# A change to a kernel

A Trainium2 kernel in raw Bass. Each change is traced through the code before it is run; then its result is given, and at the end why.

## The inputs

From the reference program:

~~~python
kernel_name = 'mk_prb_d2_jaxref_r8_78e25d'
~~~

The reference program's inputs, by name, type and shape:

~~~text
L0_attn_x: float32 [8, 256, 256]
L0_attn_Wq: float32 [256, 256]
L0_attn_Wk: float32 [256, 256]
L0_attn_Wv: float32 [256, 256]
L0_attn_Wo: float32 [256, 256]
L0_ffn_gate_w: float32 [8, 256]
L0_ffn_shared_wg: float32 [352, 256]
L0_ffn_shared_wu: float32 [352, 256]
L0_ffn_shared_wd: float32 [256, 352]
L0_ffn_exp_wg: float32 [8, 176, 256]
L0_ffn_exp_wu: float32 [8, 176, 256]
L0_ffn_exp_wd: float32 [8, 256, 176]
L1_attn_W_d_q: float32 [85, 256]
L1_attn_b_d_q: float32 [85]
L1_attn_q_norm_g: float32 [85]
L1_attn_q_norm_b: float32 [85]
L1_attn_W_u_q: float32 [256, 85]
L1_attn_b_u_q: float32 [256]
L1_attn_W_d_kv: float32 [136, 256]
L1_attn_b_d_kv: float32 [136]
L1_attn_kv_norm_g: float32 [128]
L1_attn_kv_norm_b: float32 [128]
L1_attn_W_u_kv: float32 [384, 128]
L1_attn_b_u_kv: float32 [384]
L1_attn_W_o: float32 [256, 256]
L1_attn_b_o: float32 [256]
L1_ffn_gate_W_packed: int32 [2048, 128]
L1_ffn_gate_scales: float32 [2048, 8]
L1_ffn_up_W_packed: int32 [2048, 128]
L1_ffn_up_scales: float32 [2048, 8]
L1_ffn_down_W_packed: int32 [256, 1024]
L1_ffn_down_scales: float32 [256, 64]
~~~

## The kernel

This version passes the check below. Parts that the changes do not touch are left out, as marked.

~~~python
from contextlib import ExitStack
import concourse.bass as bass
from concourse import mybir
F32 = mybir.dt.float32
F32R = mybir.dt.float32r
BF16 = mybir.dt.bfloat16
F16 = mybir.dt.float16
I32 = mybir.dt.int32
U16 = mybir.dt.uint16
U32 = mybir.dt.uint32
ALU = mybir.AluOpType
ACT = mybir.ActivationFunctionType
AX = mybir.AxisListType
P = 128
D = 256
KD = D // P
BATCHES, SEQ = 8, 256
TOKENS = BATCHES * SEQ
NT = 512
G = TOKENS // NT
# ... lines 21 to 25 left out
HALVES, HG = 2, 2
TT = HG * NT // P
TILES = 23
# ... lines 29 to 34 left out
DENOM = float(D) ** 0.5 / SEQ
MLP = 2048
T1 = MLP // P
H, DH, DN, DR = 16, 16, 8, 8
# ... lines 39 to 41 left out
SLOT = 6 * DH
MASKED = -1e30
Q_SLOTS = ((0, 1, 4), (2, 3), (5,))
K_SLOTS = ((0, 2, 5), (1, 3), (4,))
FILLS = (0, 1, 4, 5, 6, 7, 2, 3, 8, 9, 10, 11)
D_QR = D_Q + DR
C_BK, C_BQ, C_COS, C_SIN = 4, 6, 10, 12
COLS = 14
O_QKV = 3 * KD * D
O_O = 0
O_SG = O_O + KD * D
O_SU = O_SG + KD * SH_FF
O_SD = O_SU + KD * SU_W
O_E = O_SD + T0 * D
W0_COLS = O_E + N_EXP * E_COLS
PIECES0 = [(0, 896), (896, O_SD), (O_SD, O_E)] + [(O_E + e * E_COLS, O_E + (e + 1) * E_COLS) for e in range(N_EXP)]
R_MASK = P
R_DESC = R_MASK + N_EXP * TT
R_START = R_DESC + N_EXP
R_COLS = R_START + 24
ROUTE_STEPS = 31
ROUND = float(2 ** 23 + P - 1)
W4_BLOCK = 6 * 512
W4_LOADS = ((8, 12, 18), (12, 18, 21), (18, 24, 23))
A_DN = 0
A_UQ = A_DN + KD * 256
A_UKV = A_UQ + D
A_O = A_UKV + 2 * D
WA_COLS = A_O + KD * D
# ... lines 71 to 77 stand in the diff
F4_UNIT = 2.0 ** 14
W4_AT = dict(zip((8, 10, 12, 14, 16, 18, 20, 22, 24, 26, 30, 32, 34, 36, 38, 40, 42, 44), range(6, 2 * NQ)))
W4_ORDER = (6, 7, 8, 0, 1, 9, 10, 11, 4, 5, 2, 3)
IN_PLACE = 4
NP = 6
NE = 4
def transformer_blocks(nc, xT, xtok, w0, wa, turn_w, biasc, biasv, cols, spread_c, bo, ones_c, ident_c, identb_c,
                       mask_c, ones_rows, route_c, qs4, x1s, w4s, xs0, xs1, ys0, ys1, out):
    ctx = ExitStack()
    with ctx:
        def sb(name, shape, dt, where=ctx):
            return where.enter_context(nc.sbuf_tensor(name, shape, dt))
        def sem(name):
            return ctx.enter_context(nc.semaphore(name))
        wh = sb("wh", [P, W0_COLS], F32R)
        wl = sb("wl", [P, W0_COLS], F32R)
        ct = ExitStack()
        tok = sb("tok", [P, 3, 4, D], F32, ct)
        lgt0 = sb("lgt0", [P, NT], F32, ct)
        ct.close()
        ah = sb("ah", [P, WA_COLS], F32R)
        al = sb("al", [P, WA_COLS], F32R)
        x = sb("x", [P, 2, KD, NT], F32)
        ones = sb("ones", [P, P], F32)
        epsb = sb("epsb", [P, 1], F32)
        identf = sb("identf", [P, P], F32)
        slot = sb("slot", [P, HALVES, 2, TT], I32)
# ... lines 105 to 113 left out
        yl = sb("yl", [P, KD, SEQ], F32R, cy)
# ... lines 115 to 129 left out
        ce.close()
        ex = sb("ex", [P, 2, NT], F32)
        c0 = ExitStack()
        cl = ExitStack()
        late = sb("late", [P, 2 * O_QKV], F32, cl)
        cl.close()
        wqh = sb("wqh", [P, O_QKV], F32R, c0)
        wql = sb("wql", [P, O_QKV], F32R, c0)
        unit = sb("unit", [P, 1], F32, c0)
        rc = sb("rc", [P, R_COLS], F32, c0)
        bx = sb("bx", [P, 4, 6], F32, c0)
        mvx = sb("mvx", [P, G, 4, 2], F32, c0)
        sdx = sb("sdx", [P, G + 1, 4], F32, c0)
        rsx = sb("rsx", [P, G, 4], F32, c0)
        pick = sb("pick", [P, 2, N_EXP * TT], F32, c0)
        best = sb("best", [P, 2, TT], F32, c0)
        total = sb("total", [P, 2, TT], F32, c0)
        sizes = sb("sizes", [P, N_EXP], F32, c0)
        place_f = sb("place_f", [P, 2, TT], F32, c0)
        xn = sb("xn", [P, 4, D], F32, c0)
        lgt1 = sb("lgt1", [P, NT], F32, c0)
        cv = ExitStack()
        hth = sb("hth", [P, 2, D], F32R, cv)
        htl = sb("htl", [P, 2, D], F32R, cv)
        cv.close()
        vs = sb("vs", [P, 2, NT], F32, c0)
# ... lines 156 to 165 stand in the diff
        c0.close()
        c1 = ctx
        bc = sb("bc", [P, C_W], F32, c1)
        bv = sb("bv", [P, D], F32, c1)
        gb = sb("gb", [P, COLS], F32, c1)
        bqc = sb("bqc", [P, 2, KD], F32, c1)
        bout = sb("bout", [P, KD], F32, c1)
        spreadf = sb("spreadf", [P, P], F32, c1)
        ident = sb("ident", [P, P], BF16, c1)
        maskq = sb("maskq", [P, P], BF16, c1)
        maskk = sb("maskk", [P, P], BF16, c1)
        ys = sb("ys", [P, 8, DH + 1], F32, c1)
        yr = sb("yr", [P, 8], F32, c1)
        bst = sb("bst", [P, 4, 6], F32, c1)
        mv = sb("mv", [P, 4, 2], F32, c1)
        cstd = sb("cstd", [P, 4], F32, c1)
        crs = sb("crs", [P, 4], F32, c1)
        v3 = sb("v3", [P, 2, H, 3, DH + 1], BF16, c1)
        qT = sb("qT", [P, H, SEQ], BF16, c1)
        kT = sb("kT", [P, H, SEQ], BF16, c1)
        mx = sb("mx", [P, 2, H], F32, c1)
        nm = sb("nm", [P, 2, 2, H], BF16, c1)
        mT = sb("mT", [P, SEQ], BF16, c1)
        spread = sb("spread", [P, P], F32R, c1)
        c2 = ExitStack()
        std1 = sb("std1", [P, NT], F32, c2)
        c2.close()
        cth = sb("cth", [P, 2, SEQ], F32R, c1)
        ctl = sb("ctl", [P, 2, SEQ], F32R, c1)
        yh = ctl
        qp = sb("qp", [P, 3, KD, SEQ], BF16, c1)
        kp = sb("kp", [P, 3, KD, SEQ], BF16, c1)
        ph = sb("ph", [P, NP, NT], F16)
# ... lines 199 to 202 left out
        qf = flat(sq)[:, 0:KD * SEQ].rearrange("p (m t) -> p m t", m=KD)
# ... lines 204 to 208 left out
        ring = [ctx.enter_context(nc.psum_tensor(f"ring{i}", [P, NT], F32)) for i in range(4)]
        pm = ctx.enter_context(nc.psum_tensor("pm", [P, NT], F32))
        pv = ctx.enter_context(nc.psum_tensor("pv", [P, NT], F32))
# ... lines 212 to 219 left out
        s_wlo = [sem(f"weights_split{i}") for i in range(2)]
# ... lines 221 to 247 left out
        s_bits, s_sclh, s_scll, s_code, s_w4 = map(
            sem, ("bit_steps", "scales_hi", "scales_split", "codes", "w4_parts"))
# ... lines 250 to 258 left out
        s_s, s_mx, s_nm, s_mtr, s_mT = map(sem, ("score_bank", "score_max", "max_split", "max_turned", "max_in"))
# ... lines 260 to 262 left out
        s_sT, s_e, s_y, s_yst, s_yn = map(
# ... lines 264 to 350 left out
        def staged(n):
            if n < EARLY:
                return stage[:, n % NS, 0:pieces[n][0].shape[1]]
            half = WA_COLS // 2
            return (late[:, 8 * D:8 * D + half], xc[:, :, :].rearrange("p k t -> p (k t)")[:, 0:half],
                    sq[:, :, :].rearrange("p k t -> p (k t)")[:, 0:3 * D])[n - EARLY]
        lo_of = {0: [0, 2, 4, 6, 8, 10, 14], 1: [1, 3, 5, 7, 9, 11, 12, 13]}
        def w0k(off, width, k, a, b):
            return slice(off + k * width + a, off + k * width + b)
# ... lines 360 to 371 left out
        def step_of(unit):
            return 2 * W4_ORDER.index(unit // 2) + unit % 2
        STORES = NQ - IN_PLACE
        def gate_up_at(t, half, k):
            return t // 4 * W4_BLOCK + (KD * half + k) * QW + t % 4 * P
        def second_gate(t):
            return t in (9, 15)
        def down_at(t):
            return t // 4 * W4_BLOCK + (2 * KD + t % 2) * QW + t % 4 // 2 * D
        block = ctx.enter_context(nc.Block())
        @block.sync
        def _(sp):
            def tokens_in(g):
                sp.dma_start(token_rows(g), xtok[:, 4 * g:4 * g + 4, :]).then_inc(s_tok[g], 16)
            def piece(n):
                if NS <= n < EARLY:
                    sp.wait_ge(s_wlo[n % 2], lo_of[n % 2].index(n - NS) + 1)
# ... lines 389 to 402 left out
            def w4_out(k):
                if not in_place(k):
                    sp.wait_ge(s_w4, 2 * (k + 1))
                    sp.dma_start(w4s[:, unit_of(k), :, :], w4hl[:, k % 2, :, :].bitcast(F32)).then_inc(s_w4out[k % 2], 16)
                if k % 2 and k // 2 + 2 < NQ:
                    codes_in(k // 2 + 2)
            def w4_load(c):
# ... lines 410 to 414 left out
                for i, dst in enumerate((wh, wl)):
                    sp.dma_start(dst[:, a * QW:b * QW].rearrange("p (n c) -> p n c", c=QW).bitcast(F32),
# ... lines 417 to 431 left out
            def clear(h):
                rows = xs_d[h].rearrange("(t p) d -> p t d", p=P)
                sp.dma_start(rows, yg[:, 0, :].unsqueeze(1).to_broadcast([P, TILES, D])).then_inc(s_fill[h], 16)
            def small_in(i):
                t, src = ((bc[:, :], biasc.partition_broadcast(P)), (bv[:, :], biasv.partition_broadcast(P)),
                          (gb[:, :], cols), (bout[:, :], bo), (spreadf[:, :], spread_c),
                          (ident[:, :], identb_c.bitcast(BF16)), (maskq[:, :], mask_c[0].bitcast(BF16)),
                          (maskk[:, :], mask_c[1].bitcast(BF16)))[i]
                sp.dma_start(t, src).then_inc(s_const if i else s_bc, 16)
            tokens_in(0)
            piece(0)
            sp.dma_start(identf[:, :], ident_c).then_inc(s_ident, 16)
            piece(1)
            tokens_in(1)
            piece(2)
            piece(3)
            x_in(0)
            piece(4)
            piece(5)
            tokens_in(2)
            tokens_in(3)
            for t, src in ((ones, ones_c), (rc, route_c)):
                sp.dma_start(t[:, :], src).then_inc(s_const, 16)
            x_in(1)
            for n in range(6, 11):
                piece(n)
            x1_out(0)
            piece(11)
            piece(12)
            sp.wait_ge(s_zero, 1)
            clear(0)
# ... lines 463 to 496 stand in the diff
                    x1_out(3)
                if q == 4:
                    sp.wait_ge(s_out, 16 * G)
                    x_in(5)
                if 6 <= q < 14:
                    small_in(q - 6)
                if q == TILES + 21:
                    w4_load(0)
                if 12 <= q < 15:
                    piece(EARLY + q - 12)
            rows_store(HALVES * PAIRS - 2)
            rows_store(HALVES * PAIRS - 1)
            w4_load(1)
            sp.wait_ge(s_ey, HALVES * TILES)
            for done in s_yd:
                sp.wait_ge(done, 16 * PAIRS)
            sp.dma_start(kT[SLOT:SLOT + 2, :, :], ones_rows.bitcast(BF16)).then_inc(s_ones, 16)
            def place(nb):
                for m in range(KD):
                    rows = slice(8 * m, 8 * m + 8)
                    def q_slots(part):
                        for i in Q_SLOTS[part]:
                            sp.dma_start(qT[i * DH:(i + 1) * DH, rows, :], qp[:, part, m, :]).then_inc(s_slot[m], 16)
                    def k_slots(part):
                        for i in K_SLOTS[part]:
                            sp.dma_start(kT[i * DH:(i + 1) * DH, rows, :], kp[:, part, m, :]).then_inc(s_slot[m], 16)
                    if nb:
                        sp.wait_ge(s_sT, 12 * nb - 6 + 6 * m)
# ... lines 525 to 549 left out
        def _(pe):
            def prod(o, lo_hi_w, x_hi, x_lo, first, last):
                w_hi, w_lo = lo_hi_w
                pe.matmul(o, w_hi, x_hi, start=first, stop=False, skip_group_check=True)
                pe.matmul(o, w_lo, x_hi, start=False, stop=False, skip_group_check=True)
                return pe.matmul(o, w_hi, x_lo, start=False, stop=last, skip_group_check=True)
# ... lines 556 to 607 left out
            def counts(h):
# ... lines 609 to 612 left out
                pe.matmul(count_bank(h)[:, 0:n], rc[:, 0:P], rs[:, 0, :], start=True, stop=True, skip_group_check=True)
                pe.matmul(count_bank(h)[:, n:2 * n], ones[:, :], rs[:, 0, :], start=True, stop=True,
                          skip_group_check=True).then_inc(s_pfx, 1)
            def qkv(g, m, j):
                which, bank, done = ((2, (0, 3), s_v), (1, (1, 0), s_k), (0, (2, 1), s_q))[j]
# ... lines 618 to 624 left out
                for k in range(KD):
# ... lines 626 to 628 left out
                    mm = prod(ring[bank[m]][:, :], (wqh[:, s], wql[:, s]), xi[:, k, :], xo[:, k, :], k == 0, k == KD - 1)
                mm.then_inc(done, 1)
            def shared(g, t):
# ... lines 632 to 641 left out
                for o, off, width in ((ring[gate_bank(t)], O_SG, SH_FF), (up_bank(g, t), O_SU, SU_W)):
                    if t == T0 - 1:
                        rows = width - t * P
                    if o is pm:
                        continue
                    for k in range(KD):
                        s = w0k(off, width, k, t * P, t * P + rows)
# ... lines 649 to 684 left out
            def expert_in(q, at):
# ... lines 686 to 690 left out
                for k in range(KD):
                    tok = slice(t * D + k * P, t * D + (k + 1) * P)
                    xi, xo = hh[:, pp % 2, tok], hl[:, pp % 2, tok]
                    cols = bass.ds(at + (O_E + k * 2 * E_FF), 2 * E_FF)
                    pe.matmul(o, xi, wh[:, cols], start=k == 0, stop=False, skip_group_check=True)
                    pe.matmul(o, xi, wl[:, cols], start=False, stop=False, skip_group_check=True)
                    mm = pe.matmul(o, xo, wh[:, cols], start=False, stop=k == KD - 1, skip_group_check=True)
# ... lines 698 to 708 left out
            def expert_out(q, at):
# ... lines 710 to 716 left out
                for c in range(2):
                    tok = slice(c * P, (c + 1) * P)
                    gi, go = hth[0:E_CH, q % 2, tok], htl[0:E_CH, q % 2, tok]
                    cols = bass.ds(at + (O_E + 4 * E_FF + c * D), D)
                    pe.matmul(o, gi, wh[0:E_CH, cols], start=c == 0, stop=False, skip_group_check=True)
                    pe.matmul(o, gi, wl[0:E_CH, cols], start=False, stop=False, skip_group_check=True)
                    mm = pe.matmul(o, go, wh[0:E_CH, cols], start=False, stop=c == 1, skip_group_check=True)
                mm.then_inc(s_ey, 1)
            def latents(nb):
# ... lines 726 to 728 left out
                for t in range(2):
                    tok = slice(hb * SEQ + t * P, hb * SEQ + (t + 1) * P)
                    o = ring[2][:, t * 256:(t + 1) * 256]
                    for k in range(KD):
                        s = w0k(A_DN, 256, k, 0, 256)
                        xx = (xh[:, k, tok], xl[:, k, tok])
                        pe.matmul(o, xx[0], ah[:, s], start=k == 0, stop=False, skip_group_check=True)
                        pe.matmul(o, xx[1], ah[:, s], start=False, stop=False, skip_group_check=True)
                        mm = pe.matmul(o, xx[0], al[:, s], start=False, stop=k == KD - 1, skip_group_check=True)
                mm.then_inc(s_cps, 1)
            pe.wait_ge(s_zero, 1)
            for _ in range(WARM):
                pe.matmul(ring[3][:, :], yg[:, 0, 0:P], yg[:, :, :].rearrange("p a d -> p (a d)"), start=True, stop=True,
                          skip_group_check=True)
            pe.wait_ge(s_ident, 16)
            turn_tokens(0)
            pe.wait_ge(s_wlo[0], 1)
            pe.wait_ge(s_wlo[1], 1)
            qkv(0, 0, 0)
            for g in range(G):
# ... lines 749 to 758 left out
                if g == 0:
                    pe.wait_ge(s_wlo[0], 2)
                    pe.wait_ge(s_wlo[1], 2)
# ... lines 762 to 765 left out
                if g == 0:
                    pe.wait_ge(s_wlo[0], 3)
# ... lines 768 to 773 left out
                if g == G - 1:
                    for i in range(2):
                        pe.wait_ge(s_wlo[i], len([n for n in lo_of[i] if n < EARLY]))
                    turn_rows(0)
                shared_down(g, 2)
            at = [None] * HALVES * TILES
            pe.wait_ge(s_rt, ROUTE_STEPS)
            at[0] = expert_at(0)
            for q in range(HALVES * TILES):
                expert_in(q, at[q])
                if q == HALVES * TILES - 1:
                    for i in range(2):
                        pe.wait_ge(s_wlo[i], len(lo_of[i]))
                    normed(G)
                    latents(0)
                if q + 1 < HALVES * TILES:
                    if q + 1 == TILES:
                        pe.wait_ge(s_rt, ROUTE_STEPS * HALVES)
                    at[q + 1] = expert_at(q + 1)
# ... lines 793 to 806 left out
                if q >= 2:
                    expert_out(q - 2, at[q - 2])
            turn_gated(HALVES * TILES - 1)
            for q in (HALVES * TILES - 2, HALVES * TILES - 1):
                expert_out(q, at[q])
            def turn_latents(nb):
                pe.wait_ge(s_cn, 4 * (nb + 1))
                for t in range(2):
                    pe.transpose(ring[2][0:D_QR, t * P:(t + 1) * P], cn[:, t, 0:D_QR], identf[:, :])
                    mm = pe.transpose(ring[2][:, SEQ + t * P:SEQ + (t + 1) * P], cn[:, t, D_QR:], identf[:, :])
                mm.then_inc(s_ctr, 1)
            def up_q(nb):
                pe.wait_ge(s_ctl, 2 * nb + 2)
                for m in range(KD):
                    s = slice(A_UQ + m * P, A_UQ + (m + 1) * P)
                    mm = prod(ring[2][:, m * SEQ:(m + 1) * SEQ], (ah[0:D_Q, s], al[0:D_Q, s]), cth[0:D_Q, 0, :],
                              ctl[0:D_Q, 0, :], True, True)
                mm.then_inc(s_qkv, 1)
            def up_k(nb):
# ... lines 826 to 828 left out
                for m in range(KD):
                    s = slice(A_UKV + m * P, A_UKV + (m + 1) * P)
                    o = ring[2][:, m * SEQ:(m + 1) * SEQ]
                    for part in (cth, ctl):
                        pe.matmul(o, spread[0:D_QR, :], part[0:D_QR, 0, :], start=part is cth, stop=False,
                                  skip_group_check=True)
                    mm = prod(o, (ah[:, s], al[:, s]), cth[:, 1, :], ctl[:, 1, :], False, True)
                mm.then_inc(s_qkv, 1)
            def up_v(nb):
                pe.wait_ge(s_kr, 2 * nb + 2)
                off = A_UKV + D
                for t in range(2):
                    th, tl = cth[:, 1, t * P:(t + 1) * P], ctl[:, 1, t * P:(t + 1) * P]
                    o = ring[2][:, t * D:(t + 1) * D]
                    pe.matmul(o, th, ah[:, off:off + D], start=True, stop=False, skip_group_check=True)
                    pe.matmul(o, tl, ah[:, off:off + D], start=False, stop=False, skip_group_check=True)
                    mm = pe.matmul(o, th, al[:, off:off + D], start=False, stop=True, skip_group_check=True)
                mm.then_inc(s_qkv, 1)
            def scores(nb, *fills):
                for j in fills:
                    if j % 6 == 0:
                        pe.wait_ge(s_slot[j // 6], SLOTS * (nb + 1))
                    if j == 0:
                        if nb == 0:
                            pe.wait_ge(s_const, 16 * 9)
                            pe.wait_ge(s_prep, SETUP0 + SETUP1)
                        else:
                            pe.wait_ge(s_e, 12 * nb)
                    if j >= 2:
                        pe.wait_ge(s_mx, 12 * nb + j - 1)
                    f = FILLS[j]
                    i = 0 if f < 4 else 1
                    width = (i + 1) * P
                    heads = range(4 * f, 4 * f + 4) if i == 0 else range(2 * (f - 4), 2 * (f - 4) + 2)
                    for n, h in enumerate(heads):
# ... lines 864 to 872 stand in the diff
                for i in range(2):
                    mm = pe.transpose(mbank[0:2 * H, i * P:(i + 1) * P],
                                      nm[:, i, :, :].rearrange("p a h -> p (a h)"), ident[:, :])
                mm.then_inc(s_mtr, 1)
            def probs(nb, *fills):
                for f in fills:
                    if f == 0:
                        pe.wait_ge(s_ones, 16)
                        pe.wait_ge(s_md, 32 * (nb + 1))
                        pe.wait_ge(s_mx, 12 * nb + 12)
                    if f >= 2:
                        pe.wait_ge(s_e, 12 * nb + f - 1)
                    hg, part = f // 3, f % 3
                    kt = 0 if part < 2 else 1
                    heads = range(4 * hg + 2 * part, 4 * hg + 2 * part + 2) if kt == 0 else \
                        range(4 * hg, 4 * hg + 4)
                    width = SEQ - kt * P
                    for n, h in enumerate(heads):
# ... lines 891 to 899 stand in the diff
                pe.wait_ge(s_phd, n + 1)
                pe.wait_ge(s_plp, 2 * n + 2)
                pe.wait_ge(s_pld, n + 1)
                if hg == 0:
                    pe.wait_ge(s_mT, nb + 1)
                    pe.wait_ge(s_vsp, 4 * (nb + 1))
                else:
                    pe.wait_ge(s_yst, 2 * n - 1)
                bank = ring[3]
                for i in range(2):
                    for hn in range(4):
                        o = bank[:, (4 * i + hn) * 51:(4 * i + hn + 1) * 51]
                        for kt in range(i + 1):
                            if kt == 0:
                                slot, col = (3 * n + hn // 2) % NP, (hn % 2) * SEQ + i * P
                            else:
                                slot, col = (3 * n + 2) % NP, hn * P
                            vv = v3[:, kt, 4 * hg + hn, :, :].rearrange("p s d -> p (s d)")
                            pe.matmul(o, ph[:, slot, col:col + P], vv, start=kt == 0, stop=False,
                                      skip_group_check=True)
                            mm = pe.matmul(o, pl[:, slot, col:col + P], vv, start=False, stop=kt == i,
                                           skip_group_check=True)
                mm.then_inc(s_y, 1)
            def turn_y(nb):
                pe.wait_ge(s_yn, 4 * nb + 4)
                for m in range(KD):
                    for i in range(2):
                        mm = pe.transpose(ring[3][:, m * SEQ + i * P:m * SEQ + (i + 1) * P],
                                          y[:, i, 8 * m:8 * m + 8, :].rearrange("p h d -> p (h d)"), identf[:, :])
                mm.then_inc(s_ytr, 1)
            def project(nb):
                g, hb = nb // 2, nb % 2
                pe.wait_ge(s_yl, nb + 1)
                for m in range(KD):
                    for k in range(KD):
                        s = w0k(A_O, D, k, m * P, (m + 1) * P)
                        mm = prod(acc[:, m, hb * SEQ:(hb + 1) * SEQ], (ah[:, s], al[:, s]), yh[:, k, :],
                                  yl[:, k, :], False, False)
                mm.then_inc(s_ao, 1)
            def half1(g, t, half):
                bank = pv if half else ring[2] if second_gate(t) else pm
                for k in range(KD):
                    c = gate_up_at(t, half, k)
                    mm = prod(bank[:, :], (wh[:, c:c + P], wl[:, c:c + P]), xh[:, k, :], xl[:, k, :], k == 0,
# ... lines 944 to 1086 left out
        def _(a):
# ... lines 1088 to 1099 left out
            def weights(*which):
                for n in which:
                    a.wait_ge(s_stage[n % NS], 16 * (n // NS + 1))
                    if n == TURNED:
                        a.wait_ge(s_turnw, 3)
                    a.activation(pieces[n][1], staged(n), ACT.Copy).then_inc(s_whi, 1)
            def scales_hi(n):
                a.wait_ge(s_ws[n % 2], 16 * (n // 2 + 1))
                if n >= 2:
                    a.wait_ge(s_w4, 4 * (n - 1))
                a.activation(scl_h[:, n % 2, :], scl(n), ACT.Copy, scale=F4_UNIT).then_inc(s_sclh, 1)
            def activate(n, bank, rows, func):
# ... lines 1112 to 1114 left out
                a.activation(act[0:rows, n % 2, :], bank[0:rows, :], func).then_inc(s_act, 1)
# ... lines 1116 to 1177 left out
            def expert_rows(pp):
                n = pair_tiles(pp)
                a.wait_ge(s_ey, TILES * (pp // PAIRS) + 2 * (pp % PAIRS) + n)
                if 2 <= pp < HALVES * PAIRS - 1:
                    a.wait_ge(s_yd[pp % 2], 16 * (pp // 2))
                bank = (pm, pv)[pp % 2][:, 0:n * D].rearrange("p (t d) -> p t d", t=n)
                a.activation(rows_from(pp), bank, ACT.Copy).then_inc(s_yo, 1)
            a.wait_ge(s_prep, 1)
            a.activation(sdx[:, G, 0:1], epsb[:, :], ACT.Sqrt)
            token_std(0)
            weights(0, 1)
            tokens_hi(0)
            weights(2, 3)
            token_std(1)
            for g in range(G):
                v_scaled(g, 0)
                if g < G - 1:
                    tokens_hi(g + 1)
                v_scaled(g, 1)
                if g == 0:
                    weights(4)
                if g % HG:
                    logit_rows(g)
                vhat_hi(g, 0)
                if g == 1:
                    weights(8, 9)
# ... lines 1204 to 1215 stand in the diff
                    if t:
                        split_h(n - 1, ST_M[t - 1])
                    if g < 2:
                        weights(*(((5,), (6,), (7,)), ((10,), (11,), ()))[g][t])
                    if t == T0 - 1:
                        split_h(n, ST_M[t])
                if g == 0:
                    token_std(2)
# ... lines 1224 to 1232 stand in the diff
                    gated_hi(q - 1)
                if W4_AT.get(q, 1) % 2 == 0:
                    scales_hi(W4_AT[q] // 2)
                if q == 16:
                    a.wait_ge(s_disp[1], 16 * 2 * TT)
                    weights(13)
                if q == 18:
                    weights(14)
                if 8 <= q - TILES < 12:
                    weigh_first(q - TILES - 8)
                if q == TILES + 15:
                    ln_square(G)
                if q == TILES + 18:
                    ln_std(G)
                if q == TILES + 20:
                    ln_hi(G)
                if q >= 2 and pair_done(q - 2) is not None:
                    expert_rows(pair_done(q - 2))
            gated_hi(HALVES * TILES - 1)
            def latents_std(nb):
                a.wait_ge(s_bn, 8 * (nb + 1))
                a.activation(cstd[:, :], mv[:, :, 1], ACT.Sqrt, bias=epsb[:, :]).then_inc(s_cstd, 1)
            expert_rows(HALVES * PAIRS - 2)
            latents_std(0)
            expert_rows(HALVES * PAIRS - 1)
            def affine_latents(nb):
# ... lines 1259 to 1261 left out
                for w, rows in ((0, D_QR), (1, P)):
                    a.activation(ctf[0:rows, w, :], ring[2][0:rows, w * SEQ:(w + 1) * SEQ], ACT.Identity,
# ... lines 1264 to 1267 left out
            def q_first(nb):
# ... lines 1269 to 1274 left out
                for m in range(KD):
                    a.activation(qp[:, 0, m, :], ring[2][:, m * SEQ:(m + 1) * SEQ], ACT.Identity,
# ... lines 1277 to 1280 left out
            def k_first(nb):
                a.wait_ge(s_qkv, 3 * nb + 2)
                for m in range(KD):
                    a.activation(kp[:, 0, m, :], ring[2][:, m * SEQ:(m + 1) * SEQ], ACT.Identity,
# ... lines 1285 to 1288 left out
            def activate1(n):
                a.wait_ge(s_gate, n - T0 * G + 1)
                a.wait_ge(s_hl, n - 1)
                bank = ring[2] if second_gate((n - T0 * G) % T1) else pm
                a.activation(hf[:, n % 2, :], bank[:, :], ACT.Gelu_apprx_tanh).then_inc(s_act, 1)
            def place_max(nb):
                a.wait_ge(s_mtr, nb + 1)
                a.activation(mT[0:2 * H, :], ring[3][:, :].bitcast(BF16)[0:2 * H, 0:SEQ], ACT.Copy).then_inc(s_mT, 1)
                a.wait_ge(s_mT, nb + 1)
                for part in range(2):
                    a.dma_start(qT[SLOT + part:SLOT + part + 1, :, :], mT[part * H:(part + 1) * H, :]).then_inc(s_md, 16)
            def exponentials(nb, f):
                n = 12 * nb + f
                a.wait_ge(s_sT, n + 1)
# ... lines 1303 to 1404 left out
        def _(pool):
# ... lines 1406 to 1411 left out
            def weights(*which):
                for n in which:
                    pool.wait_ge(s_whi, n + 1)
                    low(pieces[n][2], staged(n), pieces[n][1]).then_inc(s_wlo[1], 1)
            def w4_parts(k):
                n = k // 2
                pool.wait_ge(s_code, k + 1)
                pool.wait_ge(s_scll, n + 1)
                at = unit_of(k) * QW
                if in_place(k):
                    pool.wait_ge(s_dn, T0 * G)
                    if at + QW > O_E + E_COLS:
                        pool.wait_ge(s_ey, TILES + 2 * N_EXP)
                    elif at + QW > O_E:
                        pool.wait_ge(s_ey, TILES + N_EXP)
                    hi, lo = wh[:, at:at + QW], wl[:, at:at + QW]
                else:
                    if stored(k):
                        pool.wait_ge(s_w4out[k % 2], 16 * stored(k))
                    hi, lo = w4hl[:, k % 2, 0, :], w4hl[:, k % 2, 1, :]
                w = codes_of(k).bitcast(F16).rearrange("p (n h) -> p n h", h=2)[:, :, 0]
                pool.tensor_tensor(hi, w, scl_h[:, n % 2, :], ALU.mult).then_inc(s_w4, 1)
                pool.tensor_tensor(lo, w, scl(n), ALU.mult).then_inc(s_w4, 1)
            def rows_out_to(h, *tiles):
                pool.wait_ge(s_rt, ROUTE_STEPS * h + 28)
                pool.wait_ge(s_fill[h], 16)
                for i in tiles:
                    for a in range(2):
                        pool.indirect_dma_start(xs_d[h][:, :], bass.IndirectOffsetOnAxis(ap=slot[:, h, a, i:i + 1], axis=0),
                                                tokens(HG * h + i // 4, i % 4), None).then_inc(s_disp[h], 16)
# ... lines 1442 to 1445 left out
                        pool.wait_ge(done, 16 * PAIRS // 2 * (1 if c == 0 else HALVES))
                if c == 0:
                    for done in s_fill:
                        pool.wait_ge(done, 16)
                elif c < 3:
                    pool.wait_ge(s_dn, T0 * G)
                elif c == 3:
                    pool.wait_ge(s_disp[1], 16 * 2 * TT)
                else:
                    pool.wait_ge(s_cbt, c // 4 * 4)
                    if c >= 8:
                        pool.wait_ge(s_plp, 16 * (c // 4 - 1))
                        pool.wait_ge(s_pld, 8 * (c // 4 - 1))
                for a in range(2):
                    pool.indirect_dma_start(back_rows(c)[:, a, :], None, ys_d[h][:, :],
                                            bass.IndirectOffsetOnAxis(ap=slot[:, h, a, i:i + 1], axis=0)).then_inc(
                        s_gat[c % 4], 16)
            pool.memset(yg[:, :, :], 0.0).then_inc(s_zero, 1)
            weights(1, 3)
            split_h(0, ST_M[0])
            weights(5)
            split_h(1, ST_M[1])
            split_h(2, ST_M[2])
            weights(7, 9)
            split_h(3, ST_M[0])
            split_h(4, ST_M[1])
# ... lines 1472 to 1494 stand in the diff
            for k in range(11, 16):
                w4_parts(k)
            for c in range(4):
                rows_back(c)
            w4_parts(16)
            w4_parts(17)
            w4_parts(18)
            w4_parts(19)
            for k in range(20, 23):
                rows_back(k - 16)
                w4_parts(k)
            w4_parts(23)
            pool.wait_ge(s_res, G)
            pool.wait_ge(s_ey, HALVES * TILES)
            pool.memset(v3[:, :, :, :, DH:], 0.0).then_inc(s_prep, 1)
            pool.wait_ge(s_prep, SETUP0 + 1)
            pool.memset(v3[:, :, :, 0, DH:], 1.0).then_inc(s_prep, 1)
            pool.wait_ge(s_prep, SETUP0 + SETUP1)
            def split_values(nb):
                if nb:
                    pool.wait_ge(s_y, 4 * nb)
                pool.wait_ge(s_vb, nb + 1)
                n = 4 * nb
                part = lambda i: v3[:, :, :, i, 0:DH]
                pool.tensor_copy(part(0), vf).then_inc(s_vsp, 1)
                pool.wait_ge(s_vsp, n + 1)
# ... lines 1521 to 1565 left out
        def _(v):
            def sub(dst, src, hi):
                return v.tensor_tensor(dst, src, hi.bitcast(F32), ALU.subtract)
            def ln_centre(n):
# ... lines 1570 to 1573 left out
                mean = ln_bank(n).unsqueeze(1).to_broadcast([P, KD, NT])
# ... lines 1575 to 1580 left out
            def ln_scale(n):
                v.wait_ge(s_rstd, 4 * (n - G + 1))
                v.tensor_tensor(xc[:, :, :], xc[:, :, :], std_of(n)[:, :].unsqueeze(1).to_broadcast([P, KD, NT]),
# ... lines 1584 to 1587 left out
            def weights(*which):
                for n in which:
                    v.wait_ge(s_whi, n + 1)
                    sub(pieces[n][2], staged(n), pieces[n][1]).then_inc(s_wlo[0], 1)
# ... lines 1592 to 1614 left out
            over_e = lambda ap: ap.unsqueeze(2).to_broadcast([P, TT, N_EXP])
            over_i = lambda ap: ap.unsqueeze(2).to_broadcast([P, N_EXP, TT])
            def choose(h, a):
                n = ROUTE_STEPS * h + 6 * a
                desc = rc[:, R_DESC:R_DESC + N_EXP].unsqueeze(1).to_broadcast([P, TT, N_EXP])
# ... lines 1620 to 1639 left out
            def shares(h):
# ... lines 1641 to 1648 left out
                v.scalar_tensor_tensor(out=share[:, h, :, :], in0=best[:, :, :], scalar=ROUTE_SCALE,
                                       in1=total[:, 1:2, :].to_broadcast([P, 2, TT]), op0=ALU.mult,
                                       op1=ALU.mult).then_inc(s_rt, 1)
            def offsets(h):
# ... lines 1653 to 1667 left out
                v.tensor_tensor_scan(end, unit[:, :].to_broadcast([P, N_EXP]), sizes[:, :], 0.0, ALU.mult,
# ... lines 1669 to 1671 left out
            def positions(h):
# ... lines 1673 to 1680 left out
                v.tensor_tensor(rt[:, 1:3, :], pick[:, :, :], rt[:, 3:4, :].to_broadcast([P, 2, n]),
# ... lines 1682 to 1687 left out
            def owners(h):
                r = ROUTE_STEPS * h
                past = rs[0:1, 0:3, :].rearrange("p a b -> p (a b)").rearrange("p (j e) -> p j e", e=N_EXP)
                v.tensor_tensor(past, rc[0:1, R_START:R_START + 24].unsqueeze(2).to_broadcast([1, 24, N_EXP]),
                                filled[0:1, 2:3, :].to_broadcast([1, 24, N_EXP]), ALU.is_ge).then_inc(s_rt, 1)
# ... lines 1693 to 1697 left out
            def attention(g, m):
# ... lines 1699 to 1705 left out
                for b in range(NT // SEQ):
                    cols = slice(b * SEQ, (b + 1) * SEQ)
                    v.tensor_tensor_scan(kvt[:, m, cols], unit[:, :].to_broadcast([P, SEQ]), vfl[:, m, cols], 0.0,
# ... lines 1709 to 1773 left out
            def gated(n, bank, rows):
# ... lines 1775 to 1779 left out
                v.tensor_tensor(hf[0:rows, n % 2, :], act[0:rows, n % 2, :], bank[0:rows, :],
# ... lines 1781 to 1783 left out
            def codes(k):
                code_bits(k)
                code_join(k)
            token_stats(0)
            token_norm(0)
            weights(0)
# ... lines 1790 to 1792 left out
            weights(2)
            v.wait_ge(s_prep, SETUP0)
            for g in range(G):
# ... lines 1796 to 1798 left out
                attention(g, 1)
                vhat_lo(g, 0)
                vhat_lo(g, 1)
                if g == 0:
                    weights(4)
                if g % HG:
                    choose(g // HG, 0)
                for t in range(T0):
                    gated(g * T0 + t, up_bank(g, t), ST_M[t])
                    if g == 0 and t == 0:
                        token_stats(2)
                        token_stats(3)
                    if g == 0 and t == 1:
                        weights(6)
                    if g == 0 and t == 2:
                        token_norm(2)
                        token_norm(3)
                    if g == 1 and t == 0:
                        weights(8)
                    if g == 1 and t == 1:
                        choose(0, 1)
                    if g == 1 and t == 2:
                        shares(0)
                        weights(10)
                        offsets(0)
                        positions(0)
# ... lines 1825 to 1842 stand in the diff
                        owners(1)
                if g in (0, 2):
                    residual(g)
            seg = (slice(0, D_Q), slice(D_QR, D_QR + D_KV))
            def bias_latents(nb):
                v.wait_ge(s_cps, nb + 1)
                if nb == 0:
                    v.wait_ge(s_bc, 16)
                both = lambda ap: ap.unsqueeze(1).to_broadcast([P, 2, ap.shape[1]])
                v.tensor_tensor(c[:, :, :], ring[2][:, :].rearrange("p (t n) -> p t n", t=2)[:, :, 0:C_W], both(bc[:, :]),
                                ALU.add).then_inc(s_c, 1)
            def latent_stats(nb):
                v.wait_ge(s_c, nb + 1)
                for t in range(2):
                    for w in range(2):
                        v.bn_stats(bst[:, 2 * t + w, :], c[:, t, seg[w]]).then_inc(s_bn, 1)
            def latent_spread(nb):
                v.wait_ge(s_bn, 8 * nb + 4)
                for i in range(4):
                    v.bn_aggr(mv[:, i, :], bst[:, i, :]).then_inc(s_bn, 1)
            rows_lo(0)
            residual(G - 1)
            for q in range(HALVES * TILES):
                expert_gated(q)
                if turned_in(q) is not None:
                    rows_lo(turned_in(q))
                if q == HALVES * TILES - 1:
# ... lines 1870 to 1875 stand in the diff
                    turn_weights()
                if q == 18:
                    weights(14)
                if 8 <= q - TILES < 12:
                    weigh_rows(q - TILES - 8)
                if q == TILES + 11:
                    add_rows(0)
                    add_rows(1)
                if q == TILES + 13:
                    add_rows(2)
                    add_rows(3)
                if q == TILES + 15:
                    ln_centre(G)
                if q == TILES + 18:
                    ln_inverse(G, 0, 1)
                if q == TILES + 19:
                    ln_inverse(G, 2, 3)
                if q == TILES + 19:
                    ln_scale(G)
                if q == TILES + 21:
                    ln_lo(G)
            latent_stats(0)
            gated_lo(HALVES * TILES - 1)
            latent_spread(0)
            v.wait_ge(s_res, G)
            def gated1(n):
# ... lines 1902 to 1918 left out
            tiles = lambda bank: bank[:, :].rearrange("p (t n) -> p t n", t=2)
            both = lambda ap: ap.unsqueeze(1).to_broadcast([P, 2, ap.shape[1]])
# ... lines 1921 to 1926 left out
            def q_rest(nb):
                v.wait_ge(s_q0, 2 * nb + 2)
                for m in range(KD):
                    v.scalar_tensor_tensor(out=qf[:, m, :], in0=ring[2][:, m * SEQ:(m + 1) * SEQ],
# ... lines 1931 to 1935 left out
            def k_rest(nb):
                v.wait_ge(s_k0, 2 * nb + 2)
                for m in range(KD):
                    v.scalar_tensor_tensor(out=kf[:, m, :], in0=ring[2][:, m * SEQ:(m + 1) * SEQ],
# ... lines 1940 to 1950 left out
            def maxima(nb, *fills):
                for j in fills:
                    v.wait_ge(s_s, 12 * nb + j + 1)
# ... lines 1954 to 1965 left out
            def normalize(nb, hg):
# ... lines 1967 to 1970 left out
                bank = ring[3][:, 0:8 * 51].rearrange("p (x s d) -> p x d s", x=8, s=3)
                v.tensor_reduce(ys[:, :, :], bank, AX.X, ALU.add).then_inc(s_yst, 1)
# ... lines 1973 to 1975 left out
                v.tensor_tensor(y[:, :, 4 * hg:4 * hg + 4, :],
                                ys[:, :, 0:DH].rearrange("p (i h) d -> p i h d", i=2),
                                yr[:, :].rearrange("p (i h) -> p i h", i=2).unsqueeze(3).to_broadcast([P, 2, 4, DH]),
# ... lines 1979 to 2109 left out
def _layouts(i):
# ... lines 2111 to 2165 left out
    up = lambda w: w[order].T.reshape(P, 4, QW)
    down = a["L1_ffn_down_W_packed"].T[:, perm].reshape(8, P, D).transpose(1, 0, 2).reshape(P, 4, QW)
    by_block = lambda *kinds: np.concatenate([w[:, i:i + 1] for i in range(4) for w in kinds], 1)
    q4 = by_block(up(a["L1_ffn_gate_W_packed"]), up(a["L1_ffn_up_W_packed"]), down)
    ups = lambda w: np.repeat(w[order].T, 16, 0).reshape(P, 4, QW)
    downs = np.repeat(a["L1_ffn_down_scales"].T[:, perm], 16, 0).reshape(8, P, D).transpose(1, 0, 2).reshape(P, 4, QW)
# ... lines 2172 to 2182 left out
    return {
# ... lines 2184 to 2188 left out
        "ones_rows": bf16(np.ones((2, H * SEQ), f)).reshape(2, H, SEQ),
        "qs4": np.stack([q4.astype(np.int32), np.ascontiguousarray(s4, f).view(np.int32)], 2),
    }
def kernel(**inputs):
# ... lines 2193 to 2205 left out
    args["w4s"] = nc.dram_tensor("w4s", (P, 2 * NQ, 2, QW), F32, kind="Internal").ap()
# ... lines 2207 to 2209 left out
    return np.ascontiguousarray(o.transpose(2, 0, 1)).reshape(BATCHES, SEQ, D)
~~~

## The check

Each version is built for the chip and then run in the instruction-level simulator with its race detector on. The run must end, and the outputs must be finite and agree with the reference within bounds. A version can fail by a data race, a semaphore race, a deadlock, NaN or inf, wrong values, a read of memory that it has not written, or a refusal by the build. The simulator fills memory that was never written with NaN and refuses most reads of bytes that still belong to an earlier tile.

## Change 1, to the kernel above

~~~diff
--- before.py
+++ after.py
@@ -71,7 +71,7 @@
 NS = 4
 STAGE = E_COLS
 EARLY, TURN_W = 13, 15
-WARM = 7
+WARM = 5
 FLIGHT = 4
 QW = 512
 NQ = 3 * MLP // QW
@@ -156,10 +156,10 @@
         cs = ExitStack()
         stage = sb("stage", [P, NS, STAGE], F32, cs)
         cs.close()
+        w4hl = sb("w4hl", [P, 2, 2, QW], F32R, c0)
         ws = sb("ws", [P, 2, 2, QW], I32, c0)
         even = sb("even", [P, 2, QW], I32, c0)
         scl_h = sb("scl_h", [P, 2, QW], BF16, c0)
-        w4hl = sb("w4hl", [P, 2, 2, QW], F32R, c0)
         vhh, vhl = hh, hl
         vfl = hf
         kvt = vs
@@ -463,34 +463,33 @@
             sp.wait_ge(s_out, 16)
             x_in(2)
             for i in range(2):
-                sp.wait_ge(s_wlo[i], len([n for n in lo_of[i] if n < EARLY]))
+                sp.wait_ge(s_wlo[i], len([n for n in lo_of[i] if n < EARLY - 1]))
             for n in range(2):
                 codes_in(n)
             x1_out(1)
             sp.wait_ge(s_out, 16 * 2)
             x_in(3)
             clear(1)
-            w4_out(0)
-            w4_out(1)
             x1_out(2)
             sp.wait_ge(s_out, 16 * 3)
             x_in(4)
-            w4_out(2)
-            w4_out(3)
             rows_load(0)
             rows_load(1)
+            w4_out(0)
+            w4_out(1)
             for q in range(HALVES * TILES):
                 if q == 0:
                     rows_load(2)
                     rows_load(3)
+                    w4_out(2)
                     rows_load(4)
                 turned = turned_in(q)
                 if turned is not None and turned + FLIGHT < HALVES * PAIRS:
                     rows_load(turned + FLIGHT)
                 if q >= 3 and pair_done(q - 3) is not None:
                     rows_store(pair_done(q - 3))
-                if q in (6, 7):
-                    w4_out(q - 2)
+                if q in (4, 7, 10):
+                    w4_out(q // 3 + 2)
                 if q - 3 in W4_AT:
                     w4_out(W4_AT[q - 3])
                 if q == 2:
@@ -864,9 +863,11 @@
                         o = ring[j % 2][:, n * width:(n + 1) * width]
                         pe.matmul(o, qT[0:SLOT, h, i * P:(i + 1) * P], kT[0:SLOT, h, 0:width], start=True, stop=False,
                                   skip_group_check=True)
-                        mm = pe.matmul(o[:, i * P:(i + 1) * P], ident[:, :], maskq[:, :], start=False, stop=True,
-                                       skip_group_check=True)
-                    mm.then_inc(s_s, 1)
+                    on_diagonal(ring[j % 2], len(heads), i * P, maskq).then_inc(s_s, 1)
+            def on_diagonal(bank, heads, at, mask):
+                blocks = bank[:, :].rearrange("p (n w) -> p n w", n=heads)[:, :, at:at + P]
+                return pe.matmul(blocks, ident[:, :], mask[:, :].unsqueeze(1).to_broadcast([P, heads, P]), start=False,
+                                 stop=True, skip_group_check=True)
             def turn_max(nb):
                 pe.wait_ge(s_nm, 2 * nb + 2)
                 mbank = ring[3][:, :].bitcast(BF16)
@@ -891,9 +892,7 @@
                         o = ring[f % 2][:, n * width:(n + 1) * width]
                         pe.matmul(o, kT[0:SLOT + 2, h, kt * P:(kt + 1) * P], qT[0:SLOT + 2, h, kt * P:SEQ], start=True,
                                   stop=False, skip_group_check=True)
-                        mm = pe.matmul(o[:, 0:P], ident[:, :], maskk[:, :], start=False, stop=True,
-                                       skip_group_check=True)
-                    mm.then_inc(s_sT, 1)
+                    on_diagonal(ring[f % 2], len(heads), 0, maskk).then_inc(s_sT, 1)
             def values(nb, hg):
                 n = 4 * nb + hg
                 pe.wait_ge(s_pha, 2 * n + 2)
@@ -1204,12 +1203,8 @@
                 if g % HG:
                     scores_of(g // HG)
                 vhat_hi(g, 1)
-                if g == G - 1:
-                    scales_hi(2)
                 for t in range(T0):
                     n = g * T0 + t
-                    if g == 2 and t:
-                        scales_hi(t - 1)
                     if t == T0 - 1 and g % HG == 0:
                         logit_rows(g)
                     activate(n, ring[gate_bank(t)], ST_M[t], ACT.Silu)
@@ -1224,9 +1219,14 @@
                     token_std(3)
                 if g == 1:
                     weights(12)
+                if g == 2:
+                    scales_hi(0)
+                    scales_hi(1)
             rows_hi(0)
             for q in range(HALVES * TILES):
                 expert_act(q)
+                if q == 1:
+                    scales_hi(2)
                 if turned_in(q) is not None:
                     rows_hi(turned_in(q))
                 if q >= 1:
@@ -1472,23 +1472,27 @@
             split_h(5, ST_M[2])
             rows_out_to(0, 0, 1)
             weights(11)
-            rows_out_to(0, 2, 3)
-            weights(12)
-            rows_out_to(0, 4, 5)
+            rows_out_to(0, 2)
             split_h(6, ST_M[0])
-            rows_out_to(0, 6)
+            rows_out_to(0, 3, 4)
             split_h(7, ST_M[1])
             split_h(8, ST_M[2])
-            rows_out_to(0, 7)
-            for k in range(4):
-                w4_parts(k)
+            weights(12)
+            rows_out_to(0, 5, 6, 7)
+            pool.wait_ge(s_wlo[1], lo_of[1].index(12) + 1)
+            w4_parts(0)
+            w4_parts(1)
             split_h(9, ST_M[0])
+            w4_parts(2)
             split_h(10, ST_M[1])
             split_h(11, ST_M[2])
-            rows_out_to(1, 0, 1, 2, 3)
+            rows_out_to(1, 0, 1)
+            w4_parts(3)
+            rows_out_to(1, 2, 3)
             w4_parts(4)
+            rows_out_to(1, 4, 5)
             w4_parts(5)
-            rows_out_to(1, 4, 5, 6, 7)
+            rows_out_to(1, 6, 7)
             for k in range(6, 11):
                 w4_parts(k)
             weights(13)
@@ -1825,18 +1829,12 @@
                         residual(1)
                     if g == 2 and t == 0:
                         owners(0)
-                    if g == 2 and t == 1:
-                        codes(0)
-                        codes(1)
                     if g == 2 and t == 2:
-                        codes(2)
-                        codes(3)
+                        for k in range(4):
+                            codes(k)
                     if g == 3 and t == 0:
                         choose(1, 1)
                         shares(1)
-                    if g == 3 and t == 1:
-                        codes(4)
-                        codes(5)
                     if g == 3 and t == 2:
                         offsets(1)
                         positions(1)
@@ -1870,6 +1868,8 @@
                     bias_latents(0)
                 if q >= 1:
                     gated_lo(q - 1)
+                if q in (2, 3):
+                    codes(q + 2)
                 if q - 1 in W4_AT:
                     codes(W4_AT[q - 1])
                 if q == 17:
~~~

### Trace

1. Hunks, in order.
- `WARM` 7 to 5: fewer warm matmuls into `ring[3]`.
- `w4hl` is allocated ahead of `ws`, `even` and `scl_h`, over the closed `stage`.
- SP: the `s_wlo` wait drops piece 12, and `w4_out(0..5)` move.
- PE: the per-head mask matmul in `scores` and `probs` becomes one `on_diagonal` over `ring[j % 2]` or `ring[f % 2]`.
- ACT: `scales_hi(0..2)` move.
- Pool: `weights(12)`, the dispatches and `w4_parts(0..5)` are reordered, with one new `s_wlo[1]` wait.
- DVE: `codes(0..3)` go to g=2, t=2, and `codes(4)`, `codes(5)` go to q=2, 3.

2. `WARM`. These products read the zeroed `yg`, and nothing counts them. The later `turn_tokens(0)` still waits `s_ident`. Closed.

3. `w4hl` over `stage`. It takes 2·2·512·4 = 8192 bytes at the start of the old stage area, and `ws` takes the next 8192. Piece 12 sits in slot 12 % 4 = 0, at bytes 0 to 4·E_COLS. Could `codes_in(0)` land on piece 12? Only if E_COLS exceeds 2048. The value is on a left-out line; a slot that size would put stage at 32 KiB. With a slot of 8192 bytes or less, `ws` misses slot 0.

4. The reduced SP wait. `lo_of[0]` below 12 is 0, 2, 4, 6, 8, 10, so 6. `lo_of[1]` below 12 is 1, 3, 5, 7, 9, 11, so 6. Slots 1, 2 and 3 last held 9, 10 and 11, all covered before `codes_in` writes `ws`. For `w4hl`, Pool waits `s_wlo[1] >= lo_of[1].index(12) + 1` = 7 before `w4_parts(0)`, and that increment ends its own read of slot 0. ACT's read of piece 12 precedes it through `pool.wait_ge(s_whi, n + 1)`. Piece 10's read is ordered through `s_code`, whose codes came in after SP's wait.

5. The `c1` overlay. `w4hl` now lies where most of `spread`, `cth`, `ctl`, `qp` and the start of `kp` fall later, instead of under `ph` and beyond. The question is whether the DMA reads in `w4_out(18)` and `w4_out(19)` are finished before ACT writes `cth`. Pool's `w4_parts` waits `s_w4out` only for stores up to `w4_out(17)`, so these two are waited for elsewhere, presumably in `w4_load`. Its wait lines, and the first lines of `affine_latents`, are left out. This remains possible, not shown.

6. SP order of `w4_out`. Before the loop: 0, 1. At q=0: 2. At q=4, 7, 10, `q // 3 + 2` gives 3, 4, 5. At q=11, `W4_AT[8]` = 6 follows. Each stored k appears once, rising, so `s_w4 >= 2 * (k + 1)` and the parity counts on `s_w4out` stay right.

7. Pool against SP. `w4_parts(2)` waits `s_w4out[0] >= 16`, from `w4_out(0)`, which SP issues after `x1_out(2)`, `rows_load(0)` and `rows_load(1)`. `x1_out(2)` needs `residual(2)`, which needs h splits 6 to 8; Pool does those before `w4_parts(0)`. `rows_load(0)` needs dispatch of half 0, issued by Pool just before. Its remaining waits are left out; a need for split 11 there would close a loop, since Pool does that split after `w4_parts(2)`. `w4_parts(5)` waits `s_w4out[1] >= 32` from `w4_out(3)` at q=4, and SP gets there on half-0 experts and `x1_out(3)` at q=2, whose h splits 9 to 11 Pool does before. No cycle appears in the printed lines.

8. DVE and ACT. `codes(0..3)` follow `gated(8)`, so Pool's `split_h(8)` is not held up by them. ACT's `scales_hi(0)` and `scales_hi(1)` need `s_ws` at 16, from SP's `codes_in(0)`, `codes_in(1)`. `scales_hi(2)` at q=1 waits `s_ws[0] >= 32`, given by `codes_in(2)` inside `w4_out(1)`, and `s_w4 >= 4`. `codes(4)` at DVE q=2 comes after that; `scales_hi(3)` at q=8 takes `codes_in(3)` from `w4_out(3)` at q=4. Order holds.

9. `on_diagonal`, names and shapes. It is defined in the PE body after `scores` but before any call runs, so the closure resolves. For i=0 in `scores`: 4 heads, w = 128, at = 0. For i=1: 2 heads, w = 256, at = 128. In `probs`, kt=0 gives 2 × 256 and kt=1 gives 4 × 128, both at 0. The moving operand is `maskq` or `maskk` with a step-0 middle dimension, at most 4·128 = 512 columns, and the output stays in one bank. bf16 operands and a 3-D pattern raise no rule seen.

10. `on_diagonal`, written bits. Take `scores(0, 0)`: f=0, heads 0..3, width 128, bank `ring[0]`. The loop still issues `pe.matmul(o, qT[...], kT[...], start=True, stop=False, ...)` per head. The Trainium skill's PSUM page states that a first-matmul flag clears the has_written bits of the whole 2 KiB bank on each quadrant written, leaving data alone. All four outputs span 128 partitions of the same bank.
- head 0: bits 0..127 set.
- head 1, `start=True`: all bits cleared, then 128..255 set.
- head 2: cleared again, 256..383 set.
- head 3: cleared again, 384..511 set.

Formerly the mask product of head n ran before head n+1's start, while head n's bits were set, so it added. Now the single mask product with `start=False` runs after all heads. It adds on columns 384..511 and overwrites on 0..383, where the bits are clear.

11. Consequence. For heads 0, 1 and 2 the q·k values are replaced by the mask itself: its allowed value on kept positions, -1e30 elsewhere. A middle trip, f=4 (i=1, 2 heads): head 0's columns 128..255 are overwritten, head 1's added. In `probs`, f=0: head 0's columns 0..127 of `ring[0]` become `maskk` alone, losing both the score and the maximum carried in rows `SLOT:SLOT + 2`. f=2 (kt=1, 4 heads): three of four heads lose theirs. The last trip, f=11, does the same.

12. Could this turn to NaN? The allowed mask value is presumably 0, so the exponential gives 1 on kept positions and 0 on masked ones. Row sums stay positive in `normalize`. The data is finite, written by the mask product, so no unwritten read arises either. Diagonal attention becomes unweighted for all but the last head of each bank, and off-diagonal blocks keep their own scale, so the mix is wrong.

13. Does anything order or race differently there? PE completes matmuls in program order, and `s_s` and `s_sT` still fire once per fill on the last product, so `maxima` and `exponentials` keep their waits. No collision is added.

14. Weighing. The overwrite in `on_diagonal` is certain on every schedule and raises no error, so it shows only against the reference. The `w4hl` overlay against the last `w4_out` reads, and the waits inside `rows_load`, are only possible faults on unseen lines. The forecast is finite but wrong attention outputs.

Verdict before the run: it gives wrong values (chance of passing: 6 in 100).

### Result

The version produced NaN or inf.

~~~text
NonfiniteError: ph has 381 nonfinite elements, 0.58135986328125%
~~~

## Trying a fix

Steps 10 and 11 found it. The lost scores also leave maxima too low, which step 12 missed: a later exponential likely exceeds float16's range in `ph`. The message's 381 elements are 0.58136% of 128 × 512, one slot's size. Only the bank's first product may start.

~~~diff
--- before.py
+++ after.py
@@ -862,5 +862,5 @@
                     for n, h in enumerate(heads):
                         o = ring[j % 2][:, n * width:(n + 1) * width]
-                        pe.matmul(o, qT[0:SLOT, h, i * P:(i + 1) * P], kT[0:SLOT, h, 0:width], start=True, stop=False,
+                        pe.matmul(o, qT[0:SLOT, h, i * P:(i + 1) * P], kT[0:SLOT, h, 0:width], start=n == 0, stop=False,
                                   skip_group_check=True)
                     on_diagonal(ring[j % 2], len(heads), i * P, maskq).then_inc(s_s, 1)
@@ -891,5 +891,5 @@
                     for n, h in enumerate(heads):
                         o = ring[f % 2][:, n * width:(n + 1) * width]
-                        pe.matmul(o, kT[0:SLOT + 2, h, kt * P:(kt + 1) * P], qT[0:SLOT + 2, h, kt * P:SEQ], start=True,
+                        pe.matmul(o, kT[0:SLOT + 2, h, kt * P:(kt + 1) * P], qT[0:SLOT + 2, h, kt * P:SEQ], start=n == 0,
                                   stop=False, skip_group_check=True)
                     on_diagonal(ring[f % 2], len(heads), 0, maskk).then_inc(s_sT, 1)
~~~

Head 0 clears the bank's bits; later heads find their disjoint columns clear, overwrite stale data and set their bits. `on_diagonal` then adds the mask to every head in both `scores` and `probs`. No wait, count or address changes. The moved `w4hl` and reordered `w4_out` calls could still hide a fault in the later feed-forward weights, but the run already got past the first `cth` write, so passing is likely. Chance of passing: 88 in 100.

The patched version passed the check.

The run confirms the cure: the check passes with `start=n == 0` in both loops, while the single mask product per bank and the moved `w4hl` stay. It adds no wait and gives up no part of the change; the printed lines show no third place to mend. The run does not show which head became nonfinite, or whether the elements were inf or NaN, nor does it test either loop's edit or any reordered hunk alone, and the patched version was not run on a chip.

## Why change 1 failed

The deciding rule, from the Trainium skill's PSUM page, is that a start clears the written bits of the whole bank, and a later product without it overwrites wherever a bit is clear. The old order was safe because each head's mask was added before the next head's start.

What the trace missed is that the two passes lose different heads. `scores` f=0 holds heads 0 to 3, so head 1 keeps no score and its maximum comes from the mask alone. `probs` f=0 holds heads 0 and 1, so head 1 keeps its real diagonal scores. Its exponential is then taken with a maximum that never saw them, and since `ph` is `F16`, a large score likely overflows to inf. The exponential's own lines are left out.

By the PSUM page's trn2 measurements the chip would lose the same sums without an error; not run there.

The trace in hindsight. Steps 10 and 11 found the real fault; step 12 went wrong, and with it step 14's claim that the fault shows only against the reference and the verdict of wrong values. Step 12 says "the exponential gives 1 on kept positions and 0 on masked ones", which covers only overwritten heads. It assumed that the heads that keep their scores stay properly normalised.

Step 9 had both groupings in hand: four heads per bank for i=0 in `scores`, two for kt=0 in `probs`. Laying them side by side shows the mismatch. With `ph = sb("ph", [P, NP, NT], F16)`, whose largest finite value is 65504, an exponent above about 11.1 gives inf before any output is compared.

Step 3 left the size of a stage slot open with a loose remark about 32 KiB. The printed code nearly closes it: the expert product has `2 * E_FF` columns, at most 512 in one bank, so the `4 * E_FF + 2 * D` columns that the expert products read are at most 1536, under 2048. That `E_COLS` holds no more than these is inferred, since its line is left out. The overlay that step 5 held possible is also in the patched version, which passed the simulator.

To carry over. When an accumulating matmul is moved or merged, check that no other group's start falls on the same PSUM bank and quadrants between it and the products to which it adds. If one does, compare which heads each pass loses, since a score kept without its maximum can overflow a float16 exponential before any value is compared.
